# A change to a kernel

A Trainium2 kernel in Tile for eight cores. Each change is traced through the code before it is run; then its result is given, and at the end why.

## The inputs

From the reference program:

~~~python
kernel_name = 'mk_macaron_d1_jaxref_r4_042ac3'
~~~

The reference program's inputs, by name, type and shape, before any split over the cores:

~~~text
L0_attn_x: bfloat16 [8, 1024, 256]
L0_attn_Wq: bfloat16 [256, 256]
L0_attn_bq: bfloat16 [256]
L0_attn_Wk: bfloat16 [256, 64]
L0_attn_bk: bfloat16 [64]
L0_attn_Wv: bfloat16 [256, 64]
L0_attn_bv: bfloat16 [64]
L0_attn_Wc: bfloat16 [64, 64]
L0_attn_We: bfloat16 [64, 64]
L0_attn_Wo: bfloat16 [256, 256]
L0_attn_bo: bfloat16 [256]
L0_attn_gamma: bfloat16 [256]
L0_attn_beta: bfloat16 [256]
L0_ffn_W_r: bfloat16 [256, 256]
L0_ffn_W_k: bfloat16 [256, 256]
L0_ffn_W_v: bfloat16 [256, 256]
L0_ffn_mu_r: bfloat16 [256]
L0_ffn_mu_k: bfloat16 [256]
~~~

## The kernel

This version passes the check below. Parts that the changes do not touch are left out, as marked.

~~~python
import numpy as np
import ml_dtypes
from contextlib import ExitStack
from concourse import bass, mybir
from concourse.libnrt import PhysicalAddress, get_dma_mask_from_physical, logical_to_physical_core_id
AF = mybir.ActivationFunctionType
OP = mybir.AluOpType
BF = mybir.dt.bfloat16
F32 = mybir.dt.float32
SEG1 = [2, 2, 2, 2]
SEG2 = [2, 2, 2, 1, 1]
SEG3 = [1, 1, 2, 1, 1, 1, 1]
VPEN = 0.1
STEPBIAS = 3.0
NEAR = 0.05
SEED, JIT, ROUNDS = 255131, 0.03, 18
LN_EPS = 1e-5
EPS = 1e-6
NEG = -1e30
PEMASK = (0,)
def input_shard_spec():
    return {"L0_attn_x": (("core_a", "core_b", "hbm"), None, None)}
def _consts():
    k = np.arange(128)
    ident = np.eye(128, dtype=np.float32)
    tri = (np.arange(64)[None, :] >= (k % 64)[:, None]).astype(np.float32)
    mneg = np.where(tri > 0, 0.0, NEG)
    blk = np.tile((k[:, None] // 16 == np.arange(8)[None, :]).astype(np.float32), (1, 4))
    par = ((k[:, None] // 16) % 2 == np.arange(2)[None, :]).astype(np.float32)
    return np.concatenate([ident, tri, blk, par, mneg], axis=1).astype(ml_dtypes.bfloat16)
class Bank:
    def __init__(self, shape, dt):
        self.shape, self.dt, self.t, self.left, self.users, self.slot = shape, dt, None, 0, 0, None
class Op:
    def __init__(self, alts, deps, banks, bias):
        self.alts, self.deps, self.banks, self.bias = alts, deps, banks, bias
        self.succ, self.prio, self.end, self.eng, self.ready_at = [], 0.0, None, None, None
def _ranges(seg):
    return [(sum(seg[:i]), n) for i, n in enumerate(seg)]
class Graph:
    LAT = 0.2
    def __init__(self):
        self.ops, self.writers, self.readers = [], {}, {}
        self.avail = {}
        self.bias = 0.0
    def add(self, alts, r=(), w=()):
        deps, banks, t0 = set(), [], 0.0
        for k in r:
            deps.update(self.writers.get(k, ()))
            t0 = max(t0, self.avail.get(k, 0.0))
        for k in w:
            deps.update(self.writers.get(k, ()))
            deps.update(self.readers.get(k, ()))
        op = Op(alts, deps, [], self.bias)
        op.t0 = t0
        deps.discard(op)
        for k in list(r) + list(w):
            b = k[0] if isinstance(k, tuple) else k
            if isinstance(b, Bank) and b not in op.banks:
                op.banks.append(b)
                b.left += 1
                b.users += 1
        for k in r:
            self.readers.setdefault(k, []).append(op)
        for k in w:
            self.writers.setdefault(k, []).append(op)
        for d in deps:
            d.succ.append(op)
        self.ops.append(op)
        return op
    def lag(self, d, e):
        return 0.0 if d == e == "T" else 0.13 if d == e else self.LAT
    def forward(self, rank):
        free, slots, busy = dict(self.free), [0.0] * 8, [None] * 8
        left, slot_of = {}, {}
        npend = [len(op.deps) for op in self.ops]
        end, eng, at = [0.0] * len(self.ops), [None] * len(self.ops), {}
        ready = [op for op in self.ops if not op.deps]
        seq, span = [], 0.0
        while ready:
            cands, lo = [], 1e9
            nfree = [slots[i] for i in range(8) if busy[i] is None]
            nfree.sort()
            for op in ready:
                ts = 0.0
                n = sum(b not in slot_of for b in op.banks)
                if n:
                    if len(nfree) < n:
                        continue
                    ts = nfree[n - 1] + self.LAT
                if op.i not in at:
                    at[op.i] = [max([op.t0] + [end[d.i] + self.lag(eng[d.i], e) for d in op.deps]) for e, _, _ in op.alts]
                best = None
                for a, (e, c, _) in enumerate(op.alts):
                    t = max(free.get(e, 0.0), at[op.i][a], ts)
                    sc = t + c + (VPEN if e == "V" else 0.0)
                    if best is None or sc < best[0] - 1e-9:
                        best = (sc, t, a)
                cands.append((best[1], op, best[2]))
                lo = min(lo, best[1])
            assert cands, "PSUM deadlock"
            t, op, a = max((c for c in cands if c[0] <= lo + NEAR), key=lambda c: rank[c[1].i])
            e, c, _ = op.alts[a]
            ready.remove(op)
            opened = {}
            for b in [b for b in op.banks if b not in slot_of]:
                j = min((j for j in range(8) if busy[j] is None), key=lambda j: slots[j])
                busy[j], slot_of[b], opened[b], left[b] = b, j, j, b.users
            seq.append((op, a, t, opened, t - free.get(e, 0.0)))
            end[op.i], eng[op.i] = t + c, e
            free[e] = t + c
            span = max(span, t + c)
            for b in op.banks:
                left[b] -= 1
                slots[slot_of[b]] = max(slots[slot_of[b]], t + c)
                if not left[b]:
                    busy[slot_of[b]] = None
            for s in op.succ:
                npend[s.i] -= 1
                if not npend[s.i]:
                    ready.append(s)
        assert len(seq) == len(self.ops)
        return span, seq
    def backward(self, seq):
        free, npend, start = {}, [len(op.succ) for op in self.ops], [0.0] * len(self.ops)
        alt, pos = {}, {}
        for op, a, t, _, _ in seq:
            alt[op.i], pos[op.i] = op.alts[a][:2], t
        ready = [op for op in self.ops if not op.succ]
        while ready:
            cands = []
            for op in ready:
                e, c = alt[op.i]
                t = max([free.get(e, 0.0)] + [start[s.i] + self.lag(e, alt[s.i][0]) for s in op.succ])
                cands.append((t, op))
            lo = min(c[0] for c in cands)
            t, op = max((c for c in cands if c[0] <= lo + NEAR), key=lambda c: pos[c[1].i])
            e, c = alt[op.i]
            ready.remove(op)
            start[op.i] = free[e] = t + c
            for d in op.deps:
                npend[d.i] -= 1
# ... lines 143 to 145 left out
    def schedule(self, alloc, keep_busy):
# ... lines 147 to 153 left out
        for it in range(ROUNDS):
            span, seq = self.forward(rank)
            if best is None or span < best[0]:
                best = (span, seq)
            if it % 6 == 5:
                span, seq = best
            rank = [x + JIT * (it % 6) * rnd.uniform(-1, 1) for x in self.backward(seq)]
        span, seq = best
        print("predicted", span)
        for op, a, t, opened, gap in seq:
            e, c, fn = op.alts[a]
            for b, j in opened.items():
                b.slot = j
                b.t = alloc(b)
            if e == "T" and gap > 0.25:
                for b in opened:
                    if b.dt == F32 and b.shape[0] == 128:
                        keep_busy(b, gap - 0.1)
                        break
            fn()
            op.end, op.eng = t + c, e
def cV(cols, k=1, ptr=0):
    return (cols / 0.96 / k + 65 + 60 * ptr) / 1e3
def cA(cols, psum=True, ap=0):
    return (cols / 1.2 + (50 if psum else 93) + 93 * ap) / 1e3
def cG(cols, cyc=2):
    return (cols * cyc / 1.4 + 185) / 1e3
def cT(cols, n=1):
    return n * max(cols * 0.5, 27) / 1e3
def kernel(tc, ins, outs):
    nc = tc.nc
    V, A, G, T = nc.vector, nc.scalar, nc.gpsimd, nc.tensor
    I = {k.replace("L0_attn_", "").replace("L0_", ""): v for k, v in ins.items()}
    out = outs[0]
    cst = nc.inline_tensor(_consts(), name="consts")
    with ExitStack() as es:
        W = es.enter_context(tc.sbuf_pool(name="w", bufs=1))
        PS = es.enter_context(tc.psum_pool(name="ps", bufs=1))
        gr = Graph()
        cnt = [0]
        def sb(shape, dt=BF):
            cnt[0] += 1
            return W.tile(shape, dt, name=f"t{cnt[0]}")
        def ps(shape, dt=F32):
            return Bank(shape, dt)
        def alloc(b):
            return PS.tile(b.shape, b.dt, tag=f"b{b.slot}", bufs=1, name=f"b{b.slot}")
        def keep_busy(b, gap):
            d = " ".join("abcde"[:len(b.shape) - 1])
            o = b.t[:].rearrange(f"p {d} -> p ({d})")
            n = min(256, int(np.prod(b.shape[1:])))
            for _ in range(int(gap * 1e3 / (n * 0.45))):
                T.matmul(o[:, 0:n], ident, ones[:, 0:n], start=True, stop=True, skip_group_check=True)
        neg1 = W.tile([128, 1], F32, name="neg1")
        V.memset(neg1[:], -1.0)
        ones = W.tile([128, 256], BF, name="ones")
        V.memset(ones[:], 1.0)
        warm = W.tile([128, 1], F32, name="warm")
        A.activation(warm[:], neg1[:], AF.Exp)
        xall = W.tile([128, 8, 256], BF, name="xall")
        cs = W.tile([128, 128 + 64 + 32 + 2 + 64], BF, name="cs")
        n0 = 2
        NS = len(SEG3)
        nc.sync.dma_start(out=xall[:, 0:n0], in_=I["x"][0, 0:128 * n0, :].rearrange("(c p) d -> p c d", p=128))
        nc.sync.dma_start(out=cs[:], in_=cst[:, :])
        muv = W.tile([128, 2, 2], BF, name="muv")
        G.dma_start(out=muv[:, 1], in_=I["ffn_mu_k"].rearrange("(j r) -> r j", j=2))
        wn = {}
        def load(n, e):
            t = W.tile([128, 2, 256], BF, name=n)
            e.dma_start(out=t[:], in_=I[n].rearrange("(o p) c -> p o c", p=128))
            wn[n] = t
            return t
# ... lines 227 to 231 left out
        wc = W.tile([64, 64], BF, name="wc")
        we = W.tile([64, 64], BF, name="we")
        nc.sync.dma_start(out=wc[:], in_=I["Wc"][:, :])
        nc.sync.dma_start(out=we[:], in_=I["We"][:, :])
        wkv_n = W.tile([128, 2, 2, 64], BF, name="wkv_n")
        nc.sync.dma_start(out=wkv_n[:, 0], in_=I["Wk"].rearrange("(o p) c -> p o c", p=128))
        nc.sync.dma_start(out=wkv_n[:, 1], in_=I["Wv"].rearrange("(o p) c -> p o c", p=128))
        bkv = W.tile([64, 2], BF, name="bkv")
# ... lines 240 to 242 left out
        rz = W.tile([128, 256], BF, name="rz")
# ... lines 244 to 248 left out
        wo = W.tile([128, 2, 256], BF, name="wo")
        bc = {}
        def load_row(n):
            bc[n] = W.tile([128, 256], BF, name=n)
            nc.sync.dma_start(out=bc[n][:], in_=I[n].rearrange("(o c) -> o c", o=1).to_broadcast([128, 256]))
        load_row("bo")
        for j in range(2):
            nc.sync.dma_start(out=wo[:, j, :], in_=I["Wo"].rearrange("(g j r) c -> j g r c", g=4, j=2)[j])
        load_row("beta")
        load_row("gamma")
        ident = cs[:, 0:128]
        tri = cs[:, 128:192]
        mneg = cs[:, 226:290]
        blk = cs[:, 192:224]
        par = W.tile([128, 2], F32, name="par")
        epsb = W.tile([128, 1], F32, name="epsb")
        V.memset(epsb[:], EPS)
        xT1 = W.tile([128, 2, 1025], BF, name="xT1")
        xT3 = W.tile([128, 2, 1025], BF, name="xT3")
        V.memset(xT1[:, :, 0:1], 0.0)
        V.memset(xT3[:, :, 0:1], 0.0)
        v1 = W.tile([128, 8, 4, 17], BF, name="v1")
        G.memset(v1[:, :, :, 16:17], 1.0)
        v1bd = W.tile([128, 16, 4, 2, 17], BF, name="v1bd")
        bz = W.tile([128, 192], BF, name="bz")
        G.memset(bz[:], 0.0)
        G.memset(bz[64:65, 64:192], 1.0)
        nhalf = W.tile([128, 2], F32, name="nhalf")
        G.memset(nhalf[:], -0.5)
        x1all = W.tile([128, 8, 256], BF, name="x1all")
        x2all = W.tile([128, 8, 256], BF, name="x2all")
        yall = W.tile([128, 8, 256], BF, name="yall")
        kft = W.tile([128, 8, 128], BF, name="kft")
        every = [W.tile([128, 8, 256 * SEG3[i]], BF, name=f"every{i}") for i in range(NS)]
        gr.avail.update({"cs": 3.45, "ffn_W_k": 3.1, "ffn_W_r": 3.85, "mu1": 4.0, "mu0": 4.1, "ffn_W_v": 5.6,
                         **{("x", i): 5.25 if i >= n0 else 2.62 for i in range(8)}, "wc": 5.8, "we": 5.9, "wkv": 6.5,
                         "bkv0": 8.0, "wq": 8.5, "rz0": 9.5, "bo": 10.0, "wo": 11.0, "beta": 11.6, "gamma": 12.2,
                         "late": 8.0})
        gr.free = {"V": 0.4, "A": 2.5, "G": 2.2}
        b9 = ps([128, 512])
        def wake():
            for _ in range(6):
                T.matmul(b9.t[:], ones[:, 0:128], ones[:].unsqueeze(1).to_broadcast([128, 2, 256]), start=True, stop=True)
        gr.add([("T", 3.4, wake)], [], [b9])
        vec = W.tile([128, 2, 2], F32, name="vec")
        omu = W.tile([128, 2, 2], F32, name="omu")
        gr.add([("V", 0.1, lambda: V.tensor_copy(par[:], cs[:, 224:226]))], ["cs"], ["par"])
        for i in (1, 0):
            gr.add([("V", 0.07, lambda i=i: V.tensor_copy(vec[:, i], muv[:, i]))], [f"mu{i}"], [f"vec{i}"])
            gr.add([("V", 0.07, lambda i=i: V.tensor_scalar(omu[:, i], muv[:, i], -1.0, 1.0, OP.mult, OP.add))],
                   [f"mu{i}"], [f"omu{i}"])
        mix = {}
        def prep_w(n, off):
            b = ps([128, 2, 256], BF)
            def tr():
                for ct in range(2):
                    for dt in range(2):
                        T.transpose(b.t[:, ct, dt * 128:(dt + 1) * 128], wn[n][:, dt, ct * 128:(ct + 1) * 128], ident)
# ... lines 307 to 309 left out
                gr.add([("V", cV(512), lambda: V.tensor_scalar_mul(wt[:], b.t[:], 0.25)),
                        ("A", cA(512), lambda: A.mul(wt[:], b.t[:], 0.25))], [b], [n + "T"])
# ... lines 312 to 316 left out
                    gr.add([("V", cV(256, 1, 1), lambda wt=wt, sc=sc, ct=ct: V.tensor_scalar_mul(
                                wt[:, ct], b.t[:, ct], sc[:, off, ct:ct + 1])),
                            ("A", cA(256, True, 1), lambda wt=wt, sc=sc, ct=ct: A.activation(
                                wt[:, ct], b.t[:, ct], AF.Copy, scale=sc[:, off, ct:ct + 1]))],
                           [b, f"vec{off}" if wt is wa else f"omu{off}"], [n + "T"])
# ... lines 322 to 326 left out
        def tr_attn():
            T.transpose(b1.t[:, 0, 0:64], wc[:], ident[0:64, 0:64])
            for kv in range(2):
                for o in range(2):
                    T.transpose(b1.t[:, 1 + 2 * kv + o, :], wkv_n[:, kv, o, :], ident)
        tsb = sb([64, 5, 128])
        gr.add([("T", cT(128, 5), tr_attn)], ["wc", "wkv", "cs"], [b1])
        def cp_attn():
            A.copy(tsb[:, 0, 0:64], b1.t[:, 0, 0:64])
            A.copy(tsb[:, 1:5, :], b1.t[:, 1:5, :])
# ... lines 337 to 341 left out
        gr.add([("V", cV(128), lambda: V.tensor_copy(
            mrep[:], b2.t[:].rearrange("i (g f) -> i g f", g=4).unsqueeze(2).to_broadcast([64, 4, 2, 16])))], [b2], ["mrep"])
        gr.add([("V", cV(64), lambda: V.tensor_copy(mm1[:], b2.t[:]))], [b2], ["mm1"])
# ... lines 345 to 347 left out
        def mm_kv():
            for o in range(2):
                T.matmul(b3.t[:, o, 0:128], tsb[:, 1 + o, :], mrf, start=True, stop=True)
                T.matmul(b3.t[:, o, 128:192], tsb[:, 3 + o, :], mm1[:], start=True, stop=True)
        gr.add([("T", cT(384), mm_kv)], ["tsb", "mrep", "mm1"], [b3])
        gr.add([("V", cV(256), lambda: V.tensor_copy(wkk[:], b3.t[:, :, 0:128]))], [b3], ["wkk"])
        gr.add([("V", cV(128), lambda: V.tensor_copy(wvv[:], b3.t[:, :, 128:192]))], [b3], ["wvv"])
        bvc = sb([64, 2, 128])
        for i in range(2):
            gr.add([("V", cV(128), lambda i=i: V.tensor_copy(bvc[:, i], bkv[:, i:i + 1].to_broadcast([64, 128])))],
                   ["bkv0"], [("bvc", i)])
        b4 = ps([128, 192])
        def mm_b():
            T.matmul(b4.t[:, 0:64], bvc[:, 1], mm1[:], start=True, stop=True)
            T.matmul(b4.t[:, 64:192], bvc[:, 0], mrf, start=True, stop=True)
        gr.add([("T", cT(96, 2), mm_b)], [("bvc", 0), ("bvc", 1), "mm1", "mrep"], [b4])
        bvh = sb([128, 192])
        def cp_b():
            V.tensor_copy(bvh[:], b4.t[:])
            V.tensor_copy(bz[0:1], bvh[0:1])
            V.tensor_tensor(bz[32:33], b4.t[32:33], bvh[32:33], OP.subtract)
# ... lines 369 to 373 left out
            gr.add([("G", cG(256, 1), lambda wqo=wqo, wqi=wqi: G.tensor_copy(wqo, wqi)),
                    ("V", cV(256, 2), lambda wqo=wqo, wqi=wqi: V.tensor_copy(wqo, wqi)),
                    ("A", cA(256, False), lambda wqo=wqo, wqi=wqi: A.copy(wqo, wqi))], ["wq"], ["wqp"])
        woc, cms, cmn, junk = sb([128, 3, 256]), sb([128, 3], F32), sb([128, 3], F32), sb([128, 256])
        wsrc = [(wo[:, 0], "wo"), (wo[:, 1], "wo"), (bc["bo"][:], "bo")]
        for i, (src, key) in enumerate(wsrc):
            gr.add([("A", cA(256, False, 1), lambda i=i, src=src: A.activation(junk[:], src, AF.Copy, accum_out=cms[:, i:i + 1])),
                    ("V", 0.34, lambda i=i, src=src: V.tensor_reduce(cms[:, i:i + 1], src, mybir.AxisListType.X, OP.add))],
                   [key], [(cms.name, i)])
            gr.add([("V", 0.067, lambda i=i: V.tensor_scalar_mul(cmn[:, i:i + 1], cms[:, i:i + 1], -1.0 / 256)),
                    ("G", 0.18, lambda i=i: G.tensor_scalar_mul(cmn[:, i:i + 1], cms[:, i:i + 1], -1.0 / 256))],
                   [(cms.name, i)], [(cmn.name, i)])
            gr.add([("V", cV(256, 4, 1), lambda i=i, src=src: V.tensor_scalar_add(woc[:, i], src, cmn[:, i:i + 1])),
                    ("A", cA(256, False, 1), lambda i=i, src=src: A.activation(woc[:, i], src, AF.Identity, bias=cmn[:, i:i + 1]))],
                   [(cmn.name, i), key], ["woc" if i < 2 else "boc"])
        def stats(src, keys, NC, psum=None):
            st, mv, rs = sb([128, NC, 6], F32), sb([128, NC, 2], F32), sb([128, NC], F32)
            for c in range(NC):
# ... lines 392 to 396 left out
            gr.add([("V", 0.067, lambda: V.tensor_scalar_add(ve[:], mv[:, :, 1], LN_EPS)),
                    ("G", 0.2, lambda: G.tensor_scalar_add(ve[:], mv[:, :, 1], LN_EPS))], vk, [ve.name])
            gr.add([("G", 0.35 + 0.16 * NC, lambda: G.tensor_tensor(rs[:], ve[:], nhalf[:, 0:NC], OP.pow))],
                   [ve.name], [rs.name])
            return mv, rs
        def ln(src, keys, NC):
            mv, rs = stats(src, keys, NC)
            xn = sb([128, NC, 256])
            for c in range(NC):
                gr.add([("V", cV(256, 4, 2), lambda c=c: V.tensor_scalar(
                    xn[:, c], src()[:, c], mv[:, c, 0:1], rs[:, c:c + 1], OP.subtract, OP.mult)),
                        ("G", 0.95, lambda c=c: G.tensor_scalar(
                            xn[:, c], src()[:, c], mv[:, c, 0:1], rs[:, c:c + 1], OP.subtract, OP.mult))],
                    [keys[c], rs.name, (mv.name, c)], [(xn.name, c)])
            return xn
        def to_chan(xn, dst, dkey, NC):
            b = ps([128, 2, 128 * NC], BF)
            def tr(c):
                for o in range(2):
                    T.transpose(b.t[:, o, c * 128:(c + 1) * 128], xn[:, c, o * 128:(o + 1) * 128], ident)
            for c in range(NC):
                gr.add([("T", cT(256), lambda c=c: tr(c))], [(xn.name, c), "cs"], [(b, c)])
            gr.add([("A", cA(256 * NC), lambda: A.copy(dst, b.t[:])),
                    ("V", cV(256 * NC), lambda: V.tensor_copy(dst, b.t[:]))], [(b, c) for c in range(NC)], [dkey])
        def ffn(src, sk, xT, xTk, tile0, NC, prev, dstall, dk):
# ... lines 422 to 424 left out
            def x():
                return src[:, tile0:tile0 + NC]
# ... lines 427 to 433 left out
            def mk():
                wa, wb = mix["ffn_W_k"]
                for dt in range(2):
                    n = 0
                    for o in range(2):
                        for w, sh in ((wa, 1), (wb, 0)):
                            T.matmul(kb.t[:, dt], w[:, o, dt * 128:(dt + 1) * 128], xT[:, o, t0 + sh:t0 + sh + N],
                                     start=n == 0, stop=n == 3)
                            n += 1
            gr.add([("T", cT(1024 * NC), mk)], xk + ["ffn_W_kT"], [kb])
            gr.add([("A", cA(256 * NC), lambda: A.activation(kr[:], kb.t[:], AF.Relu)),
                    ("V", cV(256 * NC), lambda: V.tensor_scalar_max(kr[:], kb.t[:], 0.0))], [kb], [kr.name])
            gr.add([("V", cV(256 * NC, 2), lambda: V.tensor_tensor(k2[:], kr[:], kr[:], OP.mult)),
                    ("A", cA(256 * NC, False), lambda: A.activation(k2[:], kr[:], AF.Square)),
                    ("G", cG(256 * NC), lambda: G.tensor_tensor(k2[:], kr[:], kr[:], OP.mult))], [kr.name], [k2.name])
            def mr():
                wa, wb = mix["ffn_W_r"]
                for c in range(NC):
                    n = 0
                    for o in range(2):
                        for w, sh in ((wa, 1), (wb, 0)):
                            T.matmul(rb.t[:, c], xT[:, o, t0 + c * 128 + sh:t0 + c * 128 + sh + 128], w[:, o],
                                     start=n == 0, stop=n == 3)
                            n += 1
            gr.add([("T", cT(1024 * NC), mr)], xk + ["ffn_W_rT"], [rb])
            gr.add([("A", cA(256 * NC), lambda: A.activation(th[:], rb.t[:], AF.Tanh, scale=0.5))], [rb], [th.name])
            def mvv():
                for c in range(NC):
                    for dt in range(2):
                        T.matmul(vb.t[:, c], k2[:, dt, c * 128:(c + 1) * 128], mix["ffn_W_v"][:, dt],
                                 start=dt == 0, stop=dt == 1)
            gr.add([("T", cT(512 * NC), mvv)], [k2.name, "ffn_W_vT"], [vb])
            gr.add([("V", cV(256 * NC), lambda: V.scalar_tensor_tensor(u[:], th[:], 1.0, vb.t[:], OP.add, OP.mult))],
                   [th.name, vb], [u.name])
            gr.add([("V", cV(256 * NC, 2), lambda: V.tensor_tensor(dst, u[:], x(), OP.add)),
                    ("G", cG(256 * NC), lambda: G.tensor_tensor(dst, u[:], x(), OP.add))], [u.name] + xkey, dkey)
        def attn(s, tile0, NC):
# ... lines 471 to 475 left out
            gr.add([("G", cG(256 * NC), lambda: G.tensor_tensor(x1b[:], x1, bb, OP.add)),
                    ("V", cV(256 * NC, 2), lambda: V.tensor_tensor(x1b[:], x1, bb, OP.add))], xk + ["beta"], [x1b.name])
            xn = ln(lambda: x1, xk, NC)
            NB = 2 * NC
            xnb = sb([128, NC, 256])
            ob = woc[:, 2].unsqueeze(1).to_broadcast([128, NC, 256])
            gr.add([("G", cG(256 * NC), lambda: G.tensor_tensor(xnb[:], xn[:], ob, OP.add)),
                    ("V", cV(256 * NC, 2), lambda: V.tensor_tensor(xnb[:], xn[:], ob, OP.add))],
                   [(xn.name, c) for c in range(NC)] + ["boc"], [xnb.name])
# ... lines 485 to 487 left out
            def mk():
                for o in range(2):
                    T.matmul(kb.t[:], wkk[:, o], xT[:, o], start=o == 0, stop=False)
                T.matmul(kb.t[:], bz[:, 64:192], ones[:, 0:N], start=False, stop=True)
# ... lines 492 to 495 left out
            gr.add([("V", cV(N), lambda: V.scalar_tensor_tensor(kf[:], ke[:], 1.0, kb.t[:], OP.min, OP.max))],
                   [kb, ke.name], [kf.name])
            for p in range(2):
                gr.add([("V", cV(N, 4, 1), lambda p=p: V.tensor_scalar_mul(kfm[:, :, p], kfb, par[:, p:p + 1])),
                        ("A", cA(N, False, 1), lambda p=p: A.activation(kfm[:, :, p], kfb, AF.Copy, scale=par[:, p:p + 1]))],
                       [kf.name, "par"], [kfm.name])
            tbk = ps([128, NC, 128], BF)
            def trk():
                for c in range(NC):
                    T.transpose(tbk.t[:, c], kf[:, c * 128:(c + 1) * 128], ident)
            gr.add([("T", cT(N), trk)], [kf.name], [tbk])
            gr.add([("A", cA(N), lambda: A.copy(kft[:, tile0:tile0 + NC, :], tbk.t[:])),
                    ("V", cV(N), lambda: V.tensor_copy(kft[:, tile0:tile0 + NC, :], tbk.t[:]))], [tbk], [("kft", s)])
            vz = v1bd[:, 2 * tile0:2 * tile0 + NB]
            def vinit():
                for p in range(2):
                    G.memset(vz[64 * p:64 * p + 64, :, :, 1 - p, :], 0.0)
            gr.add([("G", 0.1 + 0.2 * NC, vinit)], ["late"], [("v1bd", s, "z")])
            vb = ps([128, NC, 64])
            def mv_():
                T.matmul(vb.t[:], ones[:, 0:128], bz[:, 0:64].unsqueeze(1).to_broadcast([128, NC, 64]),
                         start=True, stop=False, skip_group_check=True)
                for c in range(NC):
                    for o in range(2):
                        T.matmul(vb.t[:, c], xT[:, o, c * 128:(c + 1) * 128], wvv[:, o], start=False, stop=o == 1,
                                 skip_group_check=True)
            gr.add([("T", cT(64, 5 * NC) + 0.1, mv_)], [xT.name, "wvv", "bkv"], [vb])
            def ev(dst, src, cols):
                return [("A", cA(cols), lambda: A.copy(dst(), src())), ("V", cV(cols), lambda: V.tensor_copy(dst(), src()))]
            gr.add(ev(lambda: v1[:, tile0:tile0 + NC, :, 0:16], lambda: vb.t[:, 0:NC].rearrange("p c (g d) -> p c g d", g=4), 64 * NC),
                   [vb], [("v1", s)])
            for h in range(2):
                hp = slice(64 * h, 64 * h + 64)
                def same(e, h=h, hp=hp):
                    return lambda: e(v1bd[hp, 2 * tile0 + h:2 * tile0 + NB:2, :, h], v1[hp, tile0:tile0 + NC])
                gr.add([("G", cG(68 * NC, 1), same(G.tensor_copy)), ("V", cV(68 * NC, 2), same(V.tensor_copy)),
# ... lines 532 to 538 left out
            def mq():
                for j in range(2):
                    for o in range(2):
                        T.matmul(qb.t[:, :, j], wq[:, o, j], xT[:, o].rearrange("p (b q) -> p b q", q=64),
                                 start=o == 0 and j == 0, stop=False, skip_group_check=True)
                    T.matmul(qb.t[:, :, j], rz[:, j * 128:(j + 1) * 128], ones[:, 0:N].rearrange("p (b q) -> p b q", q=64), start=False, stop=True,
                             skip_group_check=True)
            gr.add([("T", cT(6 * N), mq)], [xT.name, "wqp", "rz0"], [qb])
            qe, qf = sb([128, NB, 2, 64]), sb([128, NB, 2, 64])
            gr.add([("A", cA(256 * NC, True, 1), lambda: A.activation(qe[:], qb.t[:], AF.Exp, bias=neg1[:]))], [qb], [qe.name])
            gr.add([("V", cV(256 * NC), lambda: V.scalar_tensor_tensor(qf[:], qe[:], 1.0, qb.t[:], OP.min, OP.max))],
                   [qb, qe.name], [qf.name])
            sT = sb([128, 4, NB, 2, 64])
            if NC:
                gs = (0, 1, 2, 3)
                sp = {g: ps([128, NB, 2, 64]) for g in gs}
                def sc(gs=gs, sp=sp):
                    for g in gs:
                        if g in PEMASK:
                            T.matmul(sp[g].t[:].rearrange("k b j q -> k (b j) q"), ident,
                                     mneg.unsqueeze(1).to_broadcast([128, 2 * NB, 64]), start=True, stop=False, skip_group_check=True)
                    for b in range(NB):
                        for g in gs:
                            r = slice(32 * g, 32 * g + 32)
                            T.matmul(sp[g].t[:, b], kfm[r, b].rearrange("r p k -> r (p k)"), qf[r, b], start=b == 0 and g not in PEMASK, stop=True,
                                     tile_position=(32 * g, 0), skip_group_check=True)
                gr.add([("T", 0.22 + 0.066 * NB + cT(256 * NC, len(PEMASK)), sc)], [kfm.name, qf.name, "cs"], [sp[g] for g in gs])
                for g in gs:
                    def tb_():
                        return tri.unsqueeze(1).to_broadcast([128, 2 * NB, 64])
                    def sv(g):
                        return sT[:, g].rearrange("k b j q -> k (b j) q")
                    if g in PEMASK:
                        gr.add([("A", cA(256 * NC), lambda g=g, sp=sp: A.activation(sT[:, g], sp[g].t[:], AF.Relu)),
                                ("V", cV(256 * NC), lambda g=g, sp=sp: V.tensor_scalar_max(sT[:, g], sp[g].t[:], 0.0))],
                               [sp[g]], [(sT.name, g)])
                        continue
                    gr.add([("A", cA(256 * NC), lambda g=g, sp=sp: A.copy(sT[:, g], sp[g].t[:])),
                            ("V", cV(256 * NC), lambda g=g, sp=sp: V.tensor_copy(sT[:, g], sp[g].t[:]))], [sp[g]], [(sT.name, g, 0)])
                    gr.add([("G", cG(256 * NC), lambda g=g: G.tensor_tensor(sv(g), sv(g), tb_(), OP.mult)),
                            ("V", cV(256 * NC, 2), lambda g=g: V.tensor_tensor(sv(g), sv(g), tb_(), OP.mult))],
                           [(sT.name, g, 0), "cs"], [(sT.name, g)])
            Sb_ = ps([128, 2 * NC, 68])
            def st():
                first = True
                def vv(t, n):
                    return v1[:, t].rearrange("p g d -> p (g d)").unsqueeze(1).to_broadcast([128, n, 68])
                for t in range(tile0):
                    T.matmul(Sb_.t[:], kft[:, t], vv(t, 2 * NC), start=first, stop=False, skip_group_check=True)
                    first = False
                for c in range(1, NC):
                    t = tile0 + c - 1
                    T.matmul(Sb_.t[:, 2 * c:], kft[:, t], vv(t, 2 * (NC - c)), start=first, stop=True, skip_group_check=True)
                    first = False
                for c in range(NC):
                    t = tile0 + c
                    T.matmul(Sb_.t[:, 2 * c + 1].rearrange("p (g d) -> p g d", g=4), kft[:, t], v1bd[:, 2 * t, :, 0, :],
                             start=first, stop=True, skip_group_check=True)
                    first = False
            gr.add([("T", cT(136 * NC, tile0 + 1), st)],
                   [("kft", i) for i in range(s + 1)] + [("v1", i) for i in range(s + 1)] + [("v1s", s), ("v1bd", s, "z")], [Sb_])
            Sb = sb([128, 2 * NC, 4, 2, 17])
            lo = 0 if s else 1
            nb = 8 * NC - 4 * lo
            def sev():
                V.tensor_tensor(Sb[:, lo:].rearrange("p s g b d -> p (s g) b d"),
                                Sb_.t[:, lo:].rearrange("p s (g d) -> p (s g) d", g=4).unsqueeze(2).to_broadcast([128, nb, 2, 17]),
                                blk[:, 0:2 * nb].rearrange("p (g b) -> p g b", b=2).unsqueeze(3).to_broadcast([128, nb, 2, 17]),
                                OP.mult)
            gr.add([("V", cV(272 * NC), sev)], [Sb_, "cs"], [Sb.name])
            yb = ps([128, NC, 256])
            for c in range(NC):
                ti = tile0 + c
                nm = ps([128, 2, 8, 17])
                def num(c=c, ti=ti, nm=nm):
                    first = True
                    for h in range(2):
                        if ti or h:
                            T.matmul(nm.t[:, h].rearrange("q h d -> q (h d)"), qf[:, 2 * c + h].rearrange("p j q -> p (j q)"),
                                     Sb[:, 2 * c + h].rearrange("p a b d -> p (a b d)"), start=first, stop=False, skip_group_check=True)
                            first = False
                    for h in range(2):
                        for g in range(4):
                            T.matmul(nm.t[:, h, 2 * g:2 * g + 2].rearrange("q p d -> q (p d)"),
                                     sT[:, g, 2 * c + h].rearrange("k j q -> k (j q)"),
                                     v1bd[:, 2 * ti + h, g].rearrange("k p d -> k (p d)"), start=False, stop=True, skip_group_check=True)
                gr.add([("T", cT(136, 2) + cT(60, 8), num)],
                       [qf.name, Sb.name, ("v1bd", s), ("v1s", s), ("v1bd", s, "z")] + [(sT.name, g) for g in range(4)], [nm])
                dn, rc, o_ = sb([128, 2, 8], F32), sb([128, 2, 8], F32), sb([128, 2, 8, 16])
                gr.add([("V", 0.082, lambda nm=nm, dn=dn: V.tensor_scalar_add(dn[:], nm.t[:, :, :, 16], EPS)),
                        ("A", 0.17, lambda nm=nm, dn=dn: A.activation(dn[:], nm.t[:, :, :, 16], AF.Identity, bias=epsb[:]))], [nm], [dn.name])
                gr.add([("V", 0.17, lambda dn=dn, rc=rc: V.reciprocal(rc[:], dn[:]))], [dn.name], [rc.name])
                def mo2(nm=nm, rc=rc, o_=o_):
                    V.tensor_tensor(o_[:], nm.t[:, :, :, 0:16], rc[:].unsqueeze(3).to_broadcast([128, 2, 8, 16]), OP.mult)
                gr.add([("V", cV(256), mo2)], [nm, rc.name], [o_.name])
                tb = ps([128, 2, 128], BF)
                def tro(o_=o_, tb=tb):
                    for h in range(2):
                        T.transpose(tb.t[:, h], o_[:, h].rearrange("q a d -> q (a d)"), ident)
# ... lines 638 to 640 left out
                        ("V", cV(256), lambda tb=tb, oT=oT: V.tensor_copy(oT[:].rearrange("p j h q -> p h j q"), tb.t[:].rearrange("p h (j q) -> p h j q", j=2)))], [tb], [oT.name])
                def my(c=c, oT=oT):
                    for j in range(2):
                        T.matmul(yb.t[:, c], oT[:, j].rearrange("p h q -> p (h q)"), woc[:, j], start=j == 0, stop=False)
                    T.matmul(yb.t[:, c], ident, xnb[:, c], start=False, stop=True)
# ... lines 646 to 649 left out
            for c in range(NC):
                gr.add([("A", cA(256) + 0.1, lambda c=c: A.activation(sq[:, c], yb.t[:, c], AF.Square, accum_out=ss[:, c:c + 1]))],
                       [(yb, c)], [(ss.name, c)])
            sk = [(ss.name, c) for c in range(NC)]
            gr.add([("V", 0.067, lambda: V.tensor_scalar(ve[:], ss[:], 1.0 / 256, LN_EPS, OP.mult, OP.add)),
                    ("G", 0.2, lambda: G.tensor_scalar(ve[:], ss[:], 1.0 / 256, LN_EPS, OP.mult, OP.add))], sk, [ve.name])
            gr.add([("G", 0.35 + 0.16 * NC, lambda: G.tensor_tensor(rs[:], ve[:], nhalf[:, 0:NC], OP.pow))],
                   [ve.name], [rs.name])
            for c in range(NC):
                gr.add([("A", cA(256, True, 1), lambda c=c: A.activation(z[:, c], yb.t[:, c], AF.Copy, scale=rs[:, c:c + 1])),
                        ("V", cV(256, 1, 1), lambda c=c: V.tensor_scalar_mul(z[:, c], yb.t[:, c], rs[:, c:c + 1]))],
                       [(yb, i) for i in range(NC)] + [rs.name], [z.name])
            gb = bc["gamma"][:].unsqueeze(1).to_broadcast([128, NC, 256])
            gr.add([("V", cV(256 * NC, 2), lambda: V.tensor_tensor(zg[:], z[:], gb, OP.mult)),
                    ("G", cG(256 * NC), lambda: G.tensor_tensor(zg[:], z[:], gb, OP.mult))], [z.name, "gamma"], [zg.name])
            gr.add([("V", cV(256 * NC, 2), lambda: V.tensor_tensor(x2, zg[:], x1b[:], OP.add)),
                    ("G", cG(256 * NC), lambda: G.tensor_tensor(x2, zg[:], x1b[:], OP.add))], [zg.name, x1b.name], [("x2", tile0 + c) for c in range(NC)])
        outr = out.rearrange("r (c p) d -> p r c d", p=128)
        with tc.collective(replica_groups=[list(range(8))], shared_outs=[e[:] for e in every], sems=NS) as cc:
            prev = None
            for t, n in _ranges(SEG1):
                gr.bias = STEPBIAS * (8 - t - n) / 2
# ... lines 672 to 698 left out
                gr.add([("G", 0.2, send)], [("y", tile0 + c) for c in range(NC)], [("sent", s)])
# ... lines 700 to 704 left out
~~~

## The check

Each version is built for the chip and then run in the instruction-level simulator with its race detector on. The run must end, and the outputs must be finite and agree with the reference within bounds. A version can fail by a data race, a semaphore race, a deadlock, NaN or inf, wrong values, a read of memory that it has not written, or a refusal by the build. The simulator fills memory that was never written with NaN and refuses most reads of bytes that still belong to an earlier tile. Tile gives a tile its slot at its first write; tiles of one tag take their slots in the order in which the code first writes them, while other ready work may be reordered; a deadlock over slots is found when the kernel is built. The race detector takes semaphore waits and drains, with what follows from them, as order. Queue order serves between TensorE's matmuls and transposes, except in the row-tile case below; on another engine it does not order a compute instruction's write after an earlier compute instruction's read, whatever the distance. It also counts as data races, when nothing orders them, two engines on one PSUM bank and 32-partition quadrant, reads included; two matmuls from different row tiles of one tiling mode into one bank and quadrant; and two Pool instructions in which different Q7 cores both read or both write the same 16 partitions, the cores being counted from each operand's start partition. A wait on an engine's compute instruction covers its earlier compute instructions. Most reads of SBUF or PSUM bytes last written under another tensor's name are refused, padding included.

## Change 1, to the kernel above

~~~diff
--- before.py
+++ after.py
@@ -11,13 +11,14 @@
 SEG2 = [2, 2, 2, 1, 1]
 SEG3 = [1, 1, 2, 1, 1, 1, 1]
 VPEN = 0.1
+FUSE = 0.3
 STEPBIAS = 3.0
 NEAR = 0.05
 SEED, JIT, ROUNDS = 255131, 0.03, 18
 LN_EPS = 1e-5
 EPS = 1e-6
 NEG = -1e30
-PEMASK = (0,)
+PEMASK = (0, 1)
 def input_shard_spec():
     return {"L0_attn_x": (("core_a", "core_b", "hbm"), None, None)}
 def _consts():
@@ -34,7 +35,7 @@
 class Op:
     def __init__(self, alts, deps, banks, bias):
         self.alts, self.deps, self.banks, self.bias = alts, deps, banks, bias
-        self.succ, self.prio, self.end, self.eng, self.ready_at = [], 0.0, None, None, None
+        self.succ, self.prio, self.end, self.eng, self.absorbs = [], 0.0, None, None, {}
 def _ranges(seg):
     return [(sum(seg[:i]), n) for i, n in enumerate(seg)]
 class Graph:
@@ -69,9 +70,9 @@
         self.ops.append(op)
         return op
     def lag(self, d, e):
-        return 0.0 if d == e == "T" else 0.13 if d == e else self.LAT
+        return 0.0 if e is None else 0.0 if d == e == "T" else 0.13 if d == e else self.LAT
     def forward(self, rank):
-        free, slots, busy = dict(self.free), [0.0] * 8, [None] * 8
+        free, slots, busy, gone = dict(self.free), [0.0] * 8, [None] * 8, {}
         left, slot_of = {}, {}
         npend = [len(op.deps) for op in self.ops]
         end, eng, at = [0.0] * len(self.ops), [None] * len(self.ops), {}
@@ -88,27 +89,38 @@
                     if len(nfree) < n:
                         continue
                     ts = nfree[n - 1] + self.LAT
+                if op.i in gone:
+                    cands.append((end[gone[op.i].i], op, -1))
+                    lo = min(lo, cands[-1][0])
+                    continue
                 if op.i not in at:
                     at[op.i] = [max([op.t0] + [end[d.i] + self.lag(eng[d.i], e) for d in op.deps]) for e, _, _ in op.alts]
                 best = None
                 for a, (e, c, _) in enumerate(op.alts):
                     t = max(free.get(e, 0.0), at[op.i][a], ts)
-                    sc = t + c + (VPEN if e == "V" else 0.0)
+                    sc = t + c + (VPEN if e == "V" else 0.0) - (FUSE if a in op.absorbs else 0.0)
                     if best is None or sc < best[0] - 1e-9:
                         best = (sc, t, a)
                 cands.append((best[1], op, best[2]))
                 lo = min(lo, best[1])
             assert cands, "PSUM deadlock"
             t, op, a = max((c for c in cands if c[0] <= lo + NEAR), key=lambda c: rank[c[1].i])
-            e, c, _ = op.alts[a]
             ready.remove(op)
+            e, c = op.alts[a][:2]
+            if a < 0:
+                e, c = None, 0.0
+            elif a in op.absorbs:
+                gone[op.absorbs[a].i] = op
             opened = {}
             for b in [b for b in op.banks if b not in slot_of]:
                 j = min((j for j in range(8) if busy[j] is None), key=lambda j: slots[j])
                 busy[j], slot_of[b], opened[b], left[b] = b, j, j, b.users
             seq.append((op, a, t, opened, t - free.get(e, 0.0)))
-            end[op.i], eng[op.i] = t + c, e
-            free[e] = t + c
+            if a < 0:
+                end[op.i], eng[op.i] = end[gone[op.i].i], eng[gone[op.i].i]
+            else:
+                end[op.i], eng[op.i] = t + c, e
+                free[e] = t + c
             span = max(span, t + c)
             for b in op.banks:
                 left[b] -= 1
@@ -125,13 +137,13 @@
         free, npend, start = {}, [len(op.succ) for op in self.ops], [0.0] * len(self.ops)
         alt, pos = {}, {}
         for op, a, t, _, _ in seq:
-            alt[op.i], pos[op.i] = op.alts[a][:2], t
+            alt[op.i], pos[op.i] = op.alts[a][:2] if a >= 0 else (None, 0.0), t
         ready = [op for op in self.ops if not op.succ]
         while ready:
             cands = []
             for op in ready:
                 e, c = alt[op.i]
-                t = max([free.get(e, 0.0)] + [start[s.i] + self.lag(e, alt[s.i][0]) for s in op.succ])
+                t = max([free.get(e, 0.0) if e else 0.0] + [start[s.i] + self.lag(e, alt[s.i][0]) for s in op.succ])
                 cands.append((t, op))
             lo = min(c[0] for c in cands)
             t, op = max((c for c in cands if c[0] <= lo + NEAR), key=lambda c: pos[c[1].i])
@@ -161,7 +173,7 @@
         span, seq = best
         print("predicted", span)
         for op, a, t, opened, gap in seq:
-            e, c, fn = op.alts[a]
+            e, c, fn = op.alts[a] if a >= 0 else (None, 0.0, lambda: None)
             for b, j in opened.items():
                 b.slot = j
                 b.t = alloc(b)
@@ -259,7 +271,7 @@
         ident = cs[:, 0:128]
         tri = cs[:, 128:192]
         mneg = cs[:, 226:290]
-        blk = cs[:, 192:224]
+        par16 = cs[:, 224:226]
         par = W.tile([128, 2], F32, name="par")
         epsb = W.tile([128, 1], F32, name="epsb")
         V.memset(epsb[:], EPS)
@@ -293,6 +305,12 @@
         vec = W.tile([128, 2, 2], F32, name="vec")
         omu = W.tile([128, 2, 2], F32, name="omu")
         gr.add([("V", 0.1, lambda: V.tensor_copy(par[:], cs[:, 224:226]))], ["cs"], ["par"])
+        ident2 = sb([128, 2, 64])
+        def mk_i2():
+            for h in range(2):
+                hp = slice(64 * h, 64 * h + 64)
+                G.tensor_copy(ident2[hp], ident[hp, hp].unsqueeze(1).to_broadcast([64, 2, 64]))
+        gr.add([("G", 2 * cG(128, 1), mk_i2)], ["cs", "late"], ["ident2"])
         for i in (1, 0):
             gr.add([("V", 0.07, lambda i=i: V.tensor_copy(vec[:, i], muv[:, i]))], [f"mu{i}"], [f"vec{i}"])
             gr.add([("V", 0.07, lambda i=i: V.tensor_scalar(omu[:, i], muv[:, i], -1.0, 1.0, OP.mult, OP.add))],
@@ -441,9 +459,11 @@
                                      start=n == 0, stop=n == 3)
                             n += 1
             gr.add([("T", cT(1024 * NC), mk)], xk + ["ffn_W_kT"], [kb])
-            gr.add([("A", cA(256 * NC), lambda: A.activation(kr[:], kb.t[:], AF.Relu)),
-                    ("V", cV(256 * NC), lambda: V.tensor_scalar_max(kr[:], kb.t[:], 0.0))], [kb], [kr.name])
-            gr.add([("V", cV(256 * NC, 2), lambda: V.tensor_tensor(k2[:], kr[:], kr[:], OP.mult)),
+            krop = gr.add([("A", cA(256 * NC), lambda: A.activation(kr[:], kb.t[:], AF.Relu)),
+                           ("V", cV(256 * NC), lambda: V.tensor_scalar_max(kr[:], kb.t[:], 0.0)),
+                           ("V", cV(256 * NC), lambda: V.scalar_tensor_tensor(k2[:], kb.t[:], 0.0, kb.t[:], OP.max, OP.mult))],
+                          [kb], [kr.name])
+            krop.absorbs[2] = gr.add([("V", cV(256 * NC, 2), lambda: V.tensor_tensor(k2[:], kr[:], kr[:], OP.mult)),
                     ("A", cA(256 * NC, False), lambda: A.activation(k2[:], kr[:], AF.Square)),
                     ("G", cG(256 * NC), lambda: G.tensor_tensor(k2[:], kr[:], kr[:], OP.mult))], [kr.name], [k2.name])
             def mr():
@@ -553,16 +573,17 @@
                 gs = (0, 1, 2, 3)
                 sp = {g: ps([128, NB, 2, 64]) for g in gs}
                 def sc(gs=gs, sp=sp):
-                    for g in gs:
-                        if g in PEMASK:
-                            T.matmul(sp[g].t[:].rearrange("k b j q -> k (b j) q"), ident,
-                                     mneg.unsqueeze(1).to_broadcast([128, 2 * NB, 64]), start=True, stop=False, skip_group_check=True)
+                    for i, g in enumerate(PEMASK):
+                        h = slice(64 * (i % 2), 64 * (i % 2) + 64)
+                        T.matmul(sp[g].t[:].rearrange("k b j q -> k (b j) q"), ident2[h].rearrange("k p m -> k (p m)"),
+                                 mneg[h].unsqueeze(1).to_broadcast([64, 2 * NB, 64]), start=True, stop=False,
+                                 tile_position=(64 * (i % 2), 0), skip_group_check=True)
                     for b in range(NB):
                         for g in gs:
                             r = slice(32 * g, 32 * g + 32)
                             T.matmul(sp[g].t[:, b], kfm[r, b].rearrange("r p k -> r (p k)"), qf[r, b], start=b == 0 and g not in PEMASK, stop=True,
                                      tile_position=(32 * g, 0), skip_group_check=True)
-                gr.add([("T", 0.22 + 0.066 * NB + cT(256 * NC, len(PEMASK)), sc)], [kfm.name, qf.name, "cs"], [sp[g] for g in gs])
+                gr.add([("T", 0.22 + 0.066 * NB + cT(256 * NC, (len(PEMASK) + 1) // 2), sc)], [kfm.name, qf.name, "cs", "ident2"], [sp[g] for g in gs])
                 for g in gs:
                     def tb_():
                         return tri.unsqueeze(1).to_broadcast([128, 2 * NB, 64])
@@ -578,34 +599,35 @@
                     gr.add([("G", cG(256 * NC), lambda g=g: G.tensor_tensor(sv(g), sv(g), tb_(), OP.mult)),
                             ("V", cV(256 * NC, 2), lambda g=g: V.tensor_tensor(sv(g), sv(g), tb_(), OP.mult))],
                            [(sT.name, g, 0), "cs"], [(sT.name, g)])
-            Sb_ = ps([128, 2 * NC, 68])
+            Sb_ = ps([128, 2 * NC, 17])
             def st():
                 first = True
+                def acc(o, t, r, stop):
+                    for g in range(4):
+                        T.matmul(o[32 * g:32 * g + 32], kft[:, t, 32 * g:32 * g + 32], r(g), start=first, stop=stop,
+                                 tile_position=(0, 32 * g), skip_group_check=True)
                 def vv(t, n):
-                    return v1[:, t].rearrange("p g d -> p (g d)").unsqueeze(1).to_broadcast([128, n, 68])
+                    return lambda g: v1[:, t, g].unsqueeze(1).to_broadcast([128, n, 17])
                 for t in range(tile0):
-                    T.matmul(Sb_.t[:], kft[:, t], vv(t, 2 * NC), start=first, stop=False, skip_group_check=True)
+                    acc(Sb_.t[:], t, vv(t, 2 * NC), False)
                     first = False
                 for c in range(1, NC):
                     t = tile0 + c - 1
-                    T.matmul(Sb_.t[:, 2 * c:], kft[:, t], vv(t, 2 * (NC - c)), start=first, stop=True, skip_group_check=True)
+                    acc(Sb_.t[:, 2 * c:], t, vv(t, 2 * (NC - c)), True)
                     first = False
                 for c in range(NC):
                     t = tile0 + c
-                    T.matmul(Sb_.t[:, 2 * c + 1].rearrange("p (g d) -> p g d", g=4), kft[:, t], v1bd[:, 2 * t, :, 0, :],
-                             start=first, stop=True, skip_group_check=True)
+                    acc(Sb_.t[:, 2 * c + 1], t, lambda g: v1bd[:, 2 * t, g, 0, :], True)
                     first = False
-            gr.add([("T", cT(136 * NC, tile0 + 1), st)],
+            gr.add([("T", cT(34 * NC, 4 * tile0) + cT(17, 8 * NC - 4), st)],
                    [("kft", i) for i in range(s + 1)] + [("v1", i) for i in range(s + 1)] + [("v1s", s), ("v1bd", s, "z")], [Sb_])
-            Sb = sb([128, 2 * NC, 4, 2, 17])
+            Sb = sb([128, 2 * NC, 2, 17])
             lo = 0 if s else 1
-            nb = 8 * NC - 4 * lo
+            nb = 2 * NC - lo
             def sev():
-                V.tensor_tensor(Sb[:, lo:].rearrange("p s g b d -> p (s g) b d"),
-                                Sb_.t[:, lo:].rearrange("p s (g d) -> p (s g) d", g=4).unsqueeze(2).to_broadcast([128, nb, 2, 17]),
-                                blk[:, 0:2 * nb].rearrange("p (g b) -> p g b", b=2).unsqueeze(3).to_broadcast([128, nb, 2, 17]),
-                                OP.mult)
-            gr.add([("V", cV(272 * NC), sev)], [Sb_, "cs"], [Sb.name])
+                V.tensor_tensor(Sb[:, lo:], Sb_.t[:, lo:].unsqueeze(2).to_broadcast([128, nb, 2, 17]),
+                                par16.unsqueeze(1).unsqueeze(3).to_broadcast([128, nb, 2, 17]), OP.mult)
+            gr.add([("V", cV(68 * NC), sev)], [Sb_, "cs"], [Sb.name])
             yb = ps([128, NC, 256])
             for c in range(NC):
                 ti = tile0 + c
@@ -614,15 +636,18 @@
                     first = True
                     for h in range(2):
                         if ti or h:
-                            T.matmul(nm.t[:, h].rearrange("q h d -> q (h d)"), qf[:, 2 * c + h].rearrange("p j q -> p (j q)"),
-                                     Sb[:, 2 * c + h].rearrange("p a b d -> p (a b d)"), start=first, stop=False, skip_group_check=True)
-                            first = False
+                            for g in range(4):
+                                r = slice(32 * g, 32 * g + 32)
+                                T.matmul(nm.t[:, h, 2 * g:2 * g + 2].rearrange("q p d -> q (p d)"), qf[r, 2 * c + h].rearrange("p j q -> p (j q)"),
+                                         Sb[r, 2 * c + h].rearrange("p b d -> p (b d)"), start=first, stop=False,
+                                         tile_position=(32 * g, 0), skip_group_check=True)
+                                first = False
                     for h in range(2):
                         for g in range(4):
                             T.matmul(nm.t[:, h, 2 * g:2 * g + 2].rearrange("q p d -> q (p d)"),
                                      sT[:, g, 2 * c + h].rearrange("k j q -> k (j q)"),
                                      v1bd[:, 2 * ti + h, g].rearrange("k p d -> k (p d)"), start=False, stop=True, skip_group_check=True)
-                gr.add([("T", cT(136, 2) + cT(60, 8), num)],
+                gr.add([("T", cT(34, 8) + cT(60, 8), num)],
                        [qf.name, Sb.name, ("v1bd", s), ("v1s", s), ("v1bd", s, "z")] + [(sT.name, g) for g in range(4)], [nm])
                 dn, rc, o_ = sb([128, 2, 8], F32), sb([128, 2, 8], F32), sb([128, 2, 8, 16])
                 gr.add([("V", 0.082, lambda nm=nm, dn=dn: V.tensor_scalar_add(dn[:], nm.t[:, :, :, 16], EPS)),
@@ -655,13 +680,16 @@
                     ("G", 0.2, lambda: G.tensor_scalar(ve[:], ss[:], 1.0 / 256, LN_EPS, OP.mult, OP.add))], sk, [ve.name])
             gr.add([("G", 0.35 + 0.16 * NC, lambda: G.tensor_tensor(rs[:], ve[:], nhalf[:, 0:NC], OP.pow))],
                    [ve.name], [rs.name])
+            gb = bc["gamma"][:]
             for c in range(NC):
-                gr.add([("A", cA(256, True, 1), lambda c=c: A.activation(z[:, c], yb.t[:, c], AF.Copy, scale=rs[:, c:c + 1])),
-                        ("V", cV(256, 1, 1), lambda c=c: V.tensor_scalar_mul(z[:, c], yb.t[:, c], rs[:, c:c + 1]))],
-                       [(yb, i) for i in range(NC)] + [rs.name], [z.name])
-            gb = bc["gamma"][:].unsqueeze(1).to_broadcast([128, NC, 256])
-            gr.add([("V", cV(256 * NC, 2), lambda: V.tensor_tensor(zg[:], z[:], gb, OP.mult)),
-                    ("G", cG(256 * NC), lambda: G.tensor_tensor(zg[:], z[:], gb, OP.mult))], [z.name, "gamma"], [zg.name])
+                zop = gr.add([("A", cA(256, True, 1), lambda c=c: A.activation(z[:, c], yb.t[:, c], AF.Copy, scale=rs[:, c:c + 1])),
+                              ("V", cV(256, 1, 1), lambda c=c: V.tensor_scalar_mul(z[:, c], yb.t[:, c], rs[:, c:c + 1])),
+                              ("V", cV(256, 1, 1), lambda c=c: V.scalar_tensor_tensor(
+                                  zg[:, c], yb.t[:, c], rs[:, c:c + 1], gb, OP.mult, OP.mult))],
+                             [(yb, i) for i in range(NC)] + [rs.name, "gamma"], [(z.name, c)])
+                zop.absorbs[2] = gr.add([("V", cV(256, 2), lambda c=c: V.tensor_tensor(zg[:, c], z[:, c], gb, OP.mult)),
+                                         ("G", cG(256), lambda c=c: G.tensor_tensor(zg[:, c], z[:, c], gb, OP.mult))],
+                                        [(z.name, c), "gamma"], [zg.name])
             gr.add([("V", cV(256 * NC, 2), lambda: V.tensor_tensor(x2, zg[:], x1b[:], OP.add)),
                     ("G", cG(256 * NC), lambda: G.tensor_tensor(x2, zg[:], x1b[:], OP.add))], [zg.name, x1b.name], [("x2", tile0 + c) for c in range(NC)])
         outr = out.rearrange("r (c p) d -> p r c d", p=128)
~~~

### Trace

1. The diff in order.
 - Constants: `FUSE = 0.3`; `PEMASK` becomes `(0, 1)`.
 - Graph: `absorbs`, `gone`, and `a = -1` entries in `forward`, `backward` and `schedule`. No memory is touched.
 - `blk` gives way to `par16 = cs[:, 224:226]`.
 - `ident2`, an SBUF tile [128, 2, 64], is written by Pool.
 - ffn: a third alternative for `kr` writes `k2` directly from bank `kb`.
 - `sc`: mask matmuls with K=64 at row 0 or 64, into `sp[0]` and `sp[1]`.
 - `Sb_` shrinks to [128, 2*NC, 17]; `st` uses column tiles `(0, 32 * g)`.
 - `Sb` shrinks to [128, 2*NC, 2, 17]; `sev` multiplies by `par16`.
 - `num`: its first part becomes row tiles `(32 * g, 0)` into bank `nm`.
 - LN tail: `z` is keyed per c, and a fused alternative writes `zg[:, c]`.

2. Scheduler. Could an absorbed op be issued early, or twice? `gone[op.absorbs[a].i] = op` is set when the fused alternative is chosen. The absorbed op depends on that op through `kr.name` or `(z.name, c)`, so it becomes ready only later, and it takes the branch that appends `-1`. `schedule` then calls `lambda: None`. Its `end` and `eng` are copied from the absorber. Successors that read `k2.name` or `zg.name` depend on the absorbed op, so they are emitted after the fused instruction, and Tile tracks the real bytes. In `backward`, the conditional expression binds inside the tuple, giving `(None, 0.0)` and `t`. The printed lines agree; the parts of `backward` and `schedule` left out are not judged.

3. `ident2`. Who writes it before `sc` reads it? `mk_i2` copies `ident[0:64, 0:64]` to partitions 0..63 and `ident[64:128, 64:128]` to 64..127, each repeated twice. Both copies are Pool, SBUF to SBUF, and they use different Q7 cores (0..3 and 4..7). `sc` names the key "ident2" among its reads. The bytes are fully written under the right name.

4. Mask values. For i=0, K rows 0..63: out[p*64+k, n] = mneg[k, n]. For i=1, rows 64..127: out[p*64+k, n] = mneg[64+k, n]. `tri` uses `k % 64`, so the two halves of `mneg` are equal, and both results match the former 128-row identity product.
 Is there a row-tile conflict? The mask for g=0 goes to `sp[0]` and that for g=1 to `sp[1]`, two banks. Score matmuls with K=32 follow. `sp[1]` gets a write from row 64 of a 64-row mode and later ones from row 32 of a 32-row mode. The check counts two row tiles of one tiling mode, and these are two modes. Within the 32-row mode each `sp[g]` is written only from row tile 32g, so none of these banks is shared by row tiles of one mode.

5. `st`. Output `o[32 * g:32 * g + 32]` starts at partition 0, 32, 64 or 96, matching column tile 32g. Stationary `kft[:, t, 32g:32g+32]` is K=128, M=32. Moving is [128, n, 17] against output [32, n, 17]; the third loop has [128, 17] against [32, 17].
 Are four `start=True` writes in one bank safe? The Trainium skill's PSUM page says the zero region is the bank times the quadrants written, so each g clears only its own quadrant. `first` becomes False only after all four. With s=0, NC=2, tile0=0, the first group is c=1, which writes slots 2..3; then slots 1 and 3 are written with flag 0, so slot 1 overwrites and slot 3 adds. Slot 0 is not written, and `lo = 1` skips it. With tile0=2, two whole-width groups come first. All row positions are 0, so no row tiles differ.

6. `sev`. `Sb[:, lo:]` is [128, nb, 2, 17] with nb = 2*NC - lo. `par16.unsqueeze(1).unsqueeze(3)` is [128, 1, 2, 1], broadcast to that shape. For s=0 slot 0 stays unwritten; `num` skips it by `if ti or h`. One PSUM input, one SBUF input. The mask (k//16)%2 on rows 32g..32g+31 gives head parity inside group g, which is what the old `blk` supplied together with the group split.

7. `num`. The first trip is s=0, c=0, ti=0: h=0 is skipped and h=1 runs g=0..3:
 `T.matmul(nm.t[:, h, 2 * g:2 * g + 2]..., qf[r, ...], Sb[r, ...], start=first, stop=False, tile_position=(32 * g, 0), ...)`.
 Stationary `qf[r, 1]` is K=32, M=128; the output covers all 128 partitions, 34 columns each. `nm` is [128, 2, 8, 17] F32, 272 words or 1088 bytes, one bank. Columns: g=0 at 136..169, g=1 at 170..203, g=2 at 204..237, g=3 at 238..271.
 Does something order these four? They are consecutive TensorE instructions from row tiles 0, 32, 64 and 96 of one mode (32 rows by 128 columns), all into one bank and all four quadrants. No wait or other instruction lies between them. The keep-busy matmuls are placed only before an op's function, not inside it. The TensorE skill page describes matmuls of different row tiles running concurrently in the array, and the PSUM page says different row tiles may not access the same bank at once, with software to synchronise; it records that such writes raise a collision or give wrong sums. Disjoint columns do not help, since the rule goes by bank and quadrant. Tile supplies only queue order between two TensorE instructions, which does not cover this case.
 A middle trip (ti=2, h=0 and 1) runs eight such matmuls, where h=0 g=3 is followed by h=1 g=0, again another row tile. The last tile, ti=7, does the same. The former code used one K=128 matmul per h and had no row tiles here. The pattern is therefore an unordered bank conflict, on every schedule.

8. ffn fusion. `V.scalar_tensor_tensor(k2[:], kb.t[:], 0.0, kb.t[:], OP.max, OP.mult)` takes two tensor inputs, both in PSUM. The Trainium skill's PSUM page allows a VectorE instruction only one, and says a second is read as zeros without an error. So `k2` would be 0 wherever this alternative is chosen, and the FFN term would vanish. The choice depends on the scheduler: `sc` is lowered by 0.3 for it, against cA or cV of the same columns, so it is likely taken at times. This is a second fault, of values, or of the build if the builder tests for it; the printed lines show no such test.

9. LN fusion. `scalar_tensor_tensor(zg[:, c], yb.t[:, c], rs[:, c:c + 1], gb, ...)` has one PSUM input and SBUF `gb` of [128, 256]. "gamma" is now a read of `zop`. Each c writes its own slice of `zg`; x2 reads `zg.name`, which collects both writers. Legal and ordered.

10. Weighing. The row-tile conflict in `num` is met on every schedule, at the first attention tile. The two-PSUM-input alternative depends on the schedule and by the skill raises no error, so it would show as wrong values only in a comparison after the run; a refusal at build remains a smaller possibility. The forecast is a data race on bank `nm`.

Verdict before the run: it fails with a data race (chance of passing: 4 in 100).

### Result

The version was refused by the build.

~~~text
AssertionError: scalar_tensor_tensor: in0 and in1 cannot both be in PSUM; an instruction reads at most one non-scalar input from PSUM (copy one to SBUF first)
~~~

## Trying a fix

Step 8: in0 and in1 of the message's scalar_tensor_tensor are both `kb.t[:]` in PSUM, so that alternative and its absorption go. Step 7's row tiles in `nm` must go too: one K=128 matmul per h, with `Sb` spread over eight heads; the column tiles of `st` stay.

~~~diff
--- before.py
+++ after.py
@@ -272,5 +272,5 @@
         tri = cs[:, 128:192]
         mneg = cs[:, 226:290]
-        par16 = cs[:, 224:226]
+        blk = cs[:, 192:200]
         par = W.tile([128, 2], F32, name="par")
         epsb = W.tile([128, 1], F32, name="epsb")
@@ -460,9 +460,7 @@
                             n += 1
             gr.add([("T", cT(1024 * NC), mk)], xk + ["ffn_W_kT"], [kb])
-            krop = gr.add([("A", cA(256 * NC), lambda: A.activation(kr[:], kb.t[:], AF.Relu)),
-                           ("V", cV(256 * NC), lambda: V.tensor_scalar_max(kr[:], kb.t[:], 0.0)),
-                           ("V", cV(256 * NC), lambda: V.scalar_tensor_tensor(k2[:], kb.t[:], 0.0, kb.t[:], OP.max, OP.mult))],
-                          [kb], [kr.name])
-            krop.absorbs[2] = gr.add([("V", cV(256 * NC, 2), lambda: V.tensor_tensor(k2[:], kr[:], kr[:], OP.mult)),
+            gr.add([("A", cA(256 * NC), lambda: A.activation(kr[:], kb.t[:], AF.Relu)),
+                    ("V", cV(256 * NC), lambda: V.tensor_scalar_max(kr[:], kb.t[:], 0.0))], [kb], [kr.name])
+            gr.add([("V", cV(256 * NC, 2), lambda: V.tensor_tensor(k2[:], kr[:], kr[:], OP.mult)),
                     ("A", cA(256 * NC, False), lambda: A.activation(k2[:], kr[:], AF.Square)),
                     ("G", cG(256 * NC), lambda: G.tensor_tensor(k2[:], kr[:], kr[:], OP.mult))], [kr.name], [k2.name])
@@ -622,11 +620,11 @@
             gr.add([("T", cT(34 * NC, 4 * tile0) + cT(17, 8 * NC - 4), st)],
                    [("kft", i) for i in range(s + 1)] + [("v1", i) for i in range(s + 1)] + [("v1s", s), ("v1bd", s, "z")], [Sb_])
-            Sb = sb([128, 2 * NC, 2, 17])
+            Sb = sb([128, 2 * NC, 8, 17])
             lo = 0 if s else 1
             nb = 2 * NC - lo
             def sev():
-                V.tensor_tensor(Sb[:, lo:], Sb_.t[:, lo:].unsqueeze(2).to_broadcast([128, nb, 2, 17]),
-                                par16.unsqueeze(1).unsqueeze(3).to_broadcast([128, nb, 2, 17]), OP.mult)
-            gr.add([("V", cV(68 * NC), sev)], [Sb_, "cs"], [Sb.name])
+                V.tensor_tensor(Sb[:, lo:], Sb_.t[:, lo:].unsqueeze(2).to_broadcast([128, nb, 8, 17]),
+                                blk.unsqueeze(1).unsqueeze(3).to_broadcast([128, nb, 8, 17]), OP.mult)
+            gr.add([("V", cV(272 * NC), sev)], [Sb_, "cs"], [Sb.name])
             yb = ps([128, NC, 256])
             for c in range(NC):
@@ -637,10 +635,7 @@
                     for h in range(2):
                         if ti or h:
-                            for g in range(4):
-                                r = slice(32 * g, 32 * g + 32)
-                                T.matmul(nm.t[:, h, 2 * g:2 * g + 2].rearrange("q p d -> q (p d)"), qf[r, 2 * c + h].rearrange("p j q -> p (j q)"),
-                                         Sb[r, 2 * c + h].rearrange("p b d -> p (b d)"), start=first, stop=False,
-                                         tile_position=(32 * g, 0), skip_group_check=True)
-                                first = False
+                            T.matmul(nm.t[:, h].rearrange("q h d -> q (h d)"), qf[:, 2 * c + h].rearrange("p j q -> p (j q)"),
+                                     Sb[:, 2 * c + h].rearrange("p b d -> p (b d)"), start=first, stop=False, skip_group_check=True)
+                            first = False
                     for h in range(2):
                         for g in range(4):
@@ -648,5 +643,5 @@
                                      sT[:, g, 2 * c + h].rearrange("k j q -> k (j q)"),
                                      v1bd[:, 2 * ti + h, g].rearrange("k p d -> k (p d)"), start=False, stop=True, skip_group_check=True)
-                gr.add([("T", cT(34, 8) + cT(60, 8), num)],
+                gr.add([("T", cT(136, 2) + cT(60, 8), num)],
                        [qf.name, Sb.name, ("v1bd", s), ("v1s", s), ("v1bd", s, "z")] + [(sT.name, g) for g in range(4)], [nm])
                 dn, rc, o_ = sb([128, 2, 8], F32), sb([128, 2, 8], F32), sb([128, 2, 8, 16])
~~~

Each remaining VectorE instruction in the printed parts has at most one PSUM tensor input, and `nm` receives only full-row matmuls. `blk` is 1 where k//16 equals the head, so other heads contribute zero. `Sb` regains its earlier bytes and `ident2` adds 256 per partition. The column tiles, the two-mode mask banks, the half-range Pool copies and a new bank order remain untried; a PSUM deadlock in the greedy scheduler is possible. Passing is more likely than not. Chance of passing: 77 in 100.

The patched version passed the check.

The run confirms that the refusal is gone and that the patched version passes; it was not run on a chip. The patch cures the fault for the check. It gives up the fused relu and square, the row tiles in `num` and the smaller `Sb`, and keeps the column tiles, the mask matmuls and the `zg` fusion. No run tested the `num` and `Sb` hunks alone, so the row-tile fault they remove was never shown.

## Why change 1 failed

The Trainium skill's PSUM page sets the deciding rule: a VectorE instruction takes at most one tensor input from PSUM, and a bank named twice counts twice. Before the change, the relu went to `kr` in SBUF and was squared from there.

The fused lambda runs only if `forward` selects it. For NC=2 it scores t + 0.398, against t + 0.477 for ScalarE and t + 0.698 for plain VectorE, where t is the earliest start on the engine in question and so is the same for the two VectorE forms.

On a chip. The build refuses this version, so no program exists and nothing reaches a chip.

The trace in hindsight. Step 8 found the line and the rule, but step 10 ranked it second. Two things were assumed: that the builder probably lacked a check, since "the printed lines show no such test", and that the alternative was only "likely taken at times". Comparing the three scores would have shown that every relu sent to VectorE takes the fused form. A skill-page operand limit was also a sound reason to weigh a build refusal, and a refusal comes before any race can be detected. Step 10's forecast of a data race overlooked this order. Step 3 was also wrong about the Q7 cores: they are counted from each operand's start partition, so both copies in `mk_i2` run on cores 0..3, not on 0..3 and 4..7; the two copies still touch different partitions, and this did not decide the result.

Step 7's fault was not run, because the build stopped first. The four matmuls at `tile_position=(32 * g, 0)` into one `nm` bank do match the check's row-tile rule.

To carry over. When a VectorE op with two tensor inputs is fused onto a matmul result, count its PSUM inputs, the same bank named twice included. If a cost model chooses the form, compute its score, and rank a possible build refusal ahead of any run-time race.
